# A change to a kernel

A Trainium2 kernel in raw Bass. Each change is traced through the code before it is run; then its result is given, and at the end why.

## The inputs

The reference program's inputs, by name, type and shape:

~~~text
x: float32 [16, 256, 128]
ctx_768: float32 [16, 64, 96]
L0_attn_Wqkv: float32 [384, 128]
L0_attn_Wout: float32 [128, 128]
L0_attn_bout: float32 [128]
L0_xattn_Wq: float32 [128, 128]
L0_xattn_Wk: float32 [96, 128]
L0_xattn_Wv: float32 [96, 128]
L0_xattn_Wo: float32 [128, 128]
L0_xattn_bo: float32 [128]
L0_ffn_gate_w: float32 [64, 128]
L0_ffn_gate_b: float32 [64]
L0_ffn_w1: float32 [64, 88, 128]
L0_ffn_w2: float32 [64, 128, 88]
L0_ffn_w3: float32 [64, 88, 128]
L0_ffn_ws1: float32 [176, 128]
L0_ffn_ws2: float32 [128, 176]
L0_ffn_ws3: float32 [176, 128]
L1_attn_W_qkv: float32 [128, 3072]
L1_attn_b_qkv: float32 [3072]
L1_attn_W_out: float32 [1024, 128]
L1_attn_b_out: float32 [128]
L1_xattn_Wq: float32 [128, 1024]
L1_xattn_Wk: float32 [96, 1024]
L1_xattn_Wv: float32 [96, 1024]
L1_xattn_Wo: float32 [1024, 128]
L1_xattn_bo: float32 [128]
L1_ffn_router_prob: float32 [4, 256, 4]
L1_ffn_norm_w: float32 [128]
L1_ffn_norm_b: float32 [128]
L1_ffn_q_w: float32 [128, 128]
L1_ffn_q_b: float32 [128]
L1_ffn_k_w: float32 [128, 128]
L1_ffn_k_b: float32 [128]
L1_ffn_v_w: float32 [128, 128]
L1_ffn_v_b: float32 [128]
L1_ffn_o_w: float32 [128, 128]
L1_ffn_o_b: float32 [128]
~~~

## The kernel

This version passes the check below. Parts that the changes do not touch are left out, as marked.

~~~python
import numpy as np
import concourse.bass as bass
from concourse import mybir
from contextlib import ExitStack
FP32 = mybir.dt.float32
BF16 = mybir.dt.bfloat16
I32 = mybir.dt.int32
U32 = mybir.dt.uint32
ALU = mybir.AluOpType
ACT = mybir.ActivationFunctionType
AX = mybir.AxisListType
SEQS, T, D = 16, 256, 128
TOK = SEQS * T
CTX, DC = 64, 96
E, TOPK, CAP = 64, 6, 64
FI = 88
EPS = 1e-5
ROUNDS = CAP // 8
XW = D + E
BIG = 3.0e38
AB = (0, 1)
ITERS = SEQS // 2
class Attn:
    def __init__(self, name, heads, dh, ctx=False, causal=None, scale=None):
        self.name, self.heads, self.dh, self.ctx, self.causal = name, heads, dh, ctx, causal
        self.scale = scale
        self.big = dh == 64
        self.per = 32 // dh if not self.big else 0
        self.keys = CTX if ctx else T
L0 = Attn("L0", 16, 8, causal="inf", scale=8.0 ** -0.5)
L0X = Attn("L0X", 8, 16, ctx=True, scale=0.25)
L1 = Attn("L1", 16, 64, causal="add", scale=0.125)
L1X = Attn("L1X", 16, 64, ctx=True, scale=0.125)
L1F = Attn("L1F", 8, 16, scale=float(D) ** -0.5)
NESTED = [(e, D >> e) for e in range(4)]
S_STEPS = {L0: [(jp, kind) for jp in range(2) for kind in ("low", "high0", "high1")],
           L0X: [0], L1: list(range(8)), L1X: [0, 1],
           L1F: [(jp, qtile) for jp in range(2) for qtile in range(2)]}
ROUNDS_T = {L0: 4, L0X: 1, L1: 4, L1X: 2, L1F: 2}
def woven(*rows):
    spread = [((n + 0.5) / len(row), r, step) for r, row in enumerate(rows) for n, step in enumerate(row)]
    return [step for _, _, step in sorted(spread, key=lambda x: x[:2])]
def context_steps(a, s):
    return [("K", a, s, 0), ("CK", a, s, 0), ("V", a, s, 0)]
def project_steps(a, s):
    st = lambda kind, *n: [(kind, a, s, i) for i in n]
    scores = len(S_STEPS[a])
    if a is L1:
        out = st("Q", 0, 1) + st("C", 0) + st("S", 0, 1, 2, 3)
    elif a is L1X:
        out = st("S", 0, 1)
    elif a is L0X:
        out = st("Q", 0) + st("C", 0) + st("S", 0)
    else:
        out = st("Q", 0) + st("C", 0) + st("S", 0) + st("V", 0) + st("S", *range(1, scores))
    return out + st("N", 0)
def head_steps(a, s):
    out = []
    for g in range(ROUNDS_T[a]):
        out += [("T", a, s, g, k) for k in range(2 if a is L1 else 1)]
        if g:
            out.append(("P", a, s, g - 1))
    return out + [("P", a, s, ROUNDS_T[a] - 1)]
def tail_steps(a, s, meanwhile=()):
    if a.big:
        out = [("D", a, s, 0), *meanwhile, ("B", a, s, 0), ("B", a, s, 1), ("W", a, s, 0), ("W", a, s, 1)]
    else:
        out = [("A1", a, s, 0), *meanwhile, ("A2", a, s, 0), ("W", a, s, 0)]
    return out + [("L", a, s, 0)]
def fold_steps():
    return [("KA", "X", 0, i) for i in range(4)] + [("VW", "X", s, i) for s in AB for i in range(2)]
def phase1_streams():
    main = lambda s: project_steps(L0, s) + head_steps(L0, s) + tail_steps(L0, s)
    cross = lambda s: (context_steps(L0X, s) + [("XT", L0X, s, 0)] + project_steps(L0X, s) + head_steps(L0X, s)
                       + tail_steps(L0X, s))
    router = lambda s: ([("XT", "R", s, 0)] + [(k, "R", s, 0) for k in ("R1", "RN", "R2", "R3")]
                        + ([("RL", "R", s, i) for i in range(4)] if s == 1 else []))
    return [main(s) for s in AB] + [cross(s) for s in AB] + [router(s) for s in AB] + [fold_steps()]
def early_steps(s):
    st = lambda kind, *n: [(kind, L1, s, i) for i in n]
    return [("XT", L1, s, 0)] + st("K", 0, 1, 2, 3) + st("Q", 2, 3) + st("C", 1) + st("S", 4, 5, 6, 7)
def phase3_streams():
    front = lambda s: [("Z", "F", s, 0), ("Y", "F", s, 0), ("L", "F", s, 0)] + early_steps(s)
    values = lambda s: [("V", L1, s, i) for i in range(4)]
    main = lambda s: (project_steps(L1, s) + head_steps(L1, s)
                      + tail_steps(L1, s, [("CK", L1X, s, 0)])
                      + [("XT", L1X, s, 0)] + project_steps(L1X, s) + head_steps(L1X, s) + tail_steps(L1X, s)
                      + [("XT", L1F, s, 0)] + project_steps(L1F, s) + head_steps(L1F, s) + tail_steps(L1F, s))
    return [main(s) for s in AB] + [front(s) for s in AB] + [values(s) for s in AB]
TURNS1 = ("A B D A C G B A2 B A C B G D B C B A2 D2 C D2 B A C D G C B D C2 B D G A B C D B E D B A D E D C D A "
          "G B F B F E G F A2 E B A2 E F A F2 G F B A2 B A F B A B A C B3 C G A C2 F")
TURNS3 = ("B3 A3 B D2 A D A D A B D F A D A F B A B A B D A C D3 B C F A C B D A F A B3 C D A E A E B E C B3 D "
          "A2 B2 A2 C B2 D C A C A C B C B2 C B A B A B A B E A B A D A C B2 A2 B A B A2 B2 A2 B A B A B C A B "
          "A B2 A2 B A3 C B C A B4 A B3 A B A B2 A B A B2 A B A4 B A3")
AHEAD1, AHEAD3 = (22, 17, 6, 0, 0, 0, 0), (16, 23, 15, 15, 4, 4)
def interleaved(streams, turns, aheads):
    at = [n % len(stream) for n, stream in zip(aheads, streams)]
    out = []
    for turn in turns.split():
        k = "ABCDEFG".index(turn[0])
        for _ in range(int(turn[1:] or 1)):
            out.append((streams[k][at[k]], 1 if at[k] < aheads[k] else 0))
            at[k] = (at[k] + 1) % len(streams[k])
    assert sorted(map(str, out)) == sorted(str((step, 1 if i < n else 0)) for stream, n in zip(streams, aheads)
                                           for i, step in enumerate(stream))
    return out
UNIT_BANK = (0, 2, 4, 5, 6, 7)
UNITS = len(UNIT_BANK)
RINGS = {"p1": {"Q": (0, 1), "O": (2, 3), "M": (4, 5)},
         "p3": {"Q": (0, 1), "O": (2,), "D": (3,), "M": (4, 5)}}
def fills(step):
    kind, a = step[0], step[1]
    if kind == "S":
        return ["Q"]
    if kind == "T":
        return ["Q"] if a.big else ["Q", "Q"]
    if kind == "P":
        sums = ["D"] if a.big and step[3] == 0 else []
        if a is L1:
            return sums + ["O"]
        if a is L1X:
            return sums
        return ["O"] if step[3] == 0 else []
    if kind == "B":
        return ["Q"]
    if kind in ("D", "L", "C", "CK", "RN", "RL", "Z", "Y") or kind == "W" and step[3]:
        return []
    return ["M"]
def tilings(step):
    kind, a = step[0], step[1]
    narrow = not isinstance(a, Attn) or not a.big
    if kind in ("C", "CK", "D", "L", "RN", "RL", "Z", "Y"):
        return ()
    if kind in ("S", "T") and a in (L0, L1):
        return ((32, 128), (32, 32)) if narrow else ((64, 128), (64, 64))
    if kind in ("S", "T") and a is L1X:
        return ((128, 128),)
    if kind == "T" or kind == "S" and a is L1F:
        return ((32, 128),)
    if kind == "P":
        return {L1: ((128, 64), (128, 32)), L0X: ((128, 64),)}.get(a, ((128, 32),))
    if kind == "N" and narrow:
        return ((128, 32),)
    if kind == "R3":
        return ((64, 64),)
    if kind in ("R2", "VW") or (kind, a) == ("W", L1F):
        return ((128, 64),)
    return ((128, 128),)
def turned(steps):
    out, now = set(), None
    for step in 2 * [step for step, _ in steps]:
        own = tilings(step)
        if len(own) == 2:
            own = own[::-1] if now == own[1] else own
            (out.add if own != tilings(step) else out.discard)(step)
        now = own[-1] if own else now
    return out
class Ledger:
    def __init__(self, tag, steps):
        self.use, self.per, self.ahead = {}, [0] * UNITS, dict(steps)
        self.last = [0] * UNITS
        rings = RINGS[tag]
        turn = {k: 0 for k in rings}
        for step, ahead in steps:
            for i, kind in enumerate(fills(step)):
                ring = rings[kind]
                b = ring[turn[kind] % len(ring)]
                turn[kind] += 1
                self.use[step, i] = (b, self.per[b])
                self.per[b] += 1
                if not ahead:
                    self.last[b] = self.per[b]
    def same_unit(self, fill, other):
        return self.use[fill][0] == self.use[other][0]
def decoder_program(nc, inp, out):
    ctx = ExitStack()
    with ctx:
        def sb(name, shape, dt=FP32):
            return ctx.enter_context(nc.sbuf_tensor(name, shape, dt))
        def sem(name):
            return ctx.enter_context(nc.semaphore(name))
        def pair(name, shape, dt=FP32):
            return [sb(f"{name}{s}", shape, dt) for s in AB]
        flat = lambda t: t.rearrange("p a b -> p (a b)")
        xg = nc.dram_tensor("xg", [TOK, XW], FP32, kind="Internal").ap()
        zd = nc.dram_tensor("zd", [TOK * TOPK, D], FP32, kind="Internal").ap()
        xz = nc.dram_tensor("xz", [TOK, D], FP32, kind="Internal").ap()
        ad = nc.dram_tensor("ad", [SEQS * D, 1024], FP32, kind="Internal").ap()
        vd = nc.dram_tensor("vd", [SEQS * D, 1024], FP32, kind="Internal").ap()
        ident = sb("ident", [128, 128])
        ident_b = sb("ident_b", [128, 128], BF16)
        neg_ident = sb("neg_ident", [128, 128], BF16)
        ident_inf = sb("ident_inf", [128, 128], BF16)
        ident_add = sb("ident_add", [128, 128], BF16)
# ... lines 195 to 341 left out
        def fold_of(h):
            n = 8 * (h // 8) + 4 * (h % 2) + h // 2 % 4
            return fold_k[n // 6][0:DC, 128 * (n % 6):128 * (n % 6) + 128]
        psum = ctx.enter_context(nc.psum_tensor("psum", [128, 8, 512], FP32))
# ... lines 346 to 393 left out
        LAYERS = {"p1": (L0, L0X), "p3": (L1, L1X, L1F)}
        CASTS_K = {L1: 1, L1X: 2, L1F: 3}
        plan = {"p1": interleaved(phase1_streams(), TURNS1, AHEAD1),
                "p3": interleaved(phase3_streams(), TURNS3, AHEAD3)}
        def carry_wait(eng):
            eng.sem_inc(passed, 1)
# ... lines 400 to 404 left out
            def __init__(self, tag, it, later=0):
                self.tag, self.it, self.later, self.y = tag, it, later, sync[tag]
            def at(self, per, n):
                return self.it * per + (self.later * per + n)
            def unit_at(self, step, i, extra):
                b, n = ledger[self.tag].use[step, i]
                per = ledger[self.tag].per[b]
                return self.it * per + ((self.later + 1 - ledger[self.tag].ahead[step]) * per + n + extra)
            def may_fill(self, step, i=0):
                return self.free(step, i), self.unit_at(step, i, 1)
            def filled(self, step, i=0):
                return self.full(step, i), self.unit_at(step, i, 1)
            def drained(self, step, i=0):
                return self.free(step, i), self.unit_at(step, i, 2)
            def follows(self, step, other, i=0, j=0):
                return ledger[self.tag].same_unit((step, i), (other, j))
            def bank(self, step, i=0):
                return psum[:, UNIT_BANK[ledger[self.tag].use[step, i][0]], :]
            def pair(self, step, i=0):
                b = UNIT_BANK[ledger[self.tag].use[step, i][0]]
                return psum[:, b:b + 2, :]
            def full(self, step, i=0):
                return self.y.full[ledger[self.tag].use[step, i][0]]
            def free(self, step, i=0):
                return self.y.free[ledger[self.tag].use[step, i][0]]
            def count(self, steps, step):
                at, ahead = place[self.tag][step]
                body, n = self.it + self.later - ahead, 0
                for other in steps:
                    p, a = place[self.tag][other]
                    n += max(0, min(ITERS, body + a + (1 if p <= at else 0)))
                return n
            def summed(self, which, s):
                last = lambda a: ("W", a, s, 1 if a.big else 0)
                return self.count([last(a) for a in LAYERS[self.tag]], last(which))
            def normed(self, which, s):
                return self.count([("L", a, s, 0) for a in LAYERS[self.tag]], ("L", which, s, 0))
            def attn(self, a, s):
                first = lambda x: ("XT" if x is L1X else "Q", x, s, 0)
                return self.count([first(x) for x in LAYERS[self.tag]], first(a))
            def q_cast(self, a, s):
                cast = lambda x: ("XT" if x is L1X else "C", x, s, 0)
                return self.count([cast(x) for x in LAYERS[self.tag]], cast(a))
            def k_cast(self, a):
                return self.at(1, 1) if self.tag == "p1" else self.at(3, CASTS_K[a])
            def narrow(self, a, s):
                if self.tag == "p3":
                    return self.once()
                steps = {L0: ("C", L0, s, 0), L0X: ("CK", L0X, s, 0)}
                return self.count(list(steps.values()), steps[a])
            def divided(self, a, s):
                return self.once() if self.tag == "p3" else self.count([("A1", x, s, 0) for x in (L0, L0X)], ("A1", a, s, 0))
            def wide(self, a):
                return self.at(2, 1 if a is L1 else 2)
            def before(self):
                return View(self.tag, self.it - 1, self.later)
            def tokens(self, s):
                return tokens_t[2 * (self.it + self.later) + s]
            def once(self):
                return self.at(1, 1)
            def first(self):
                return self.it + self.later == 0
        def previous_x(a):
            return {L0X: L0, "R": L0X, L1X: L1, L1F: L1X}[a]
        def x_source(tag, a, s):
            if a is L1:
                return x_ffn[s]
            if a == "R":
                return xs[s][:, :, 0:D]
            if a is L1F:
                return x_norm[s][:, :, :]
            return x_tok[s][:, :, :]
        def tri_queries(a):
            return 128 if a is L0 else 0
        rows64 = lambda n: slice(64 * n, 64 * n + 64)
        rows32 = lambda n: slice(32 * n, 32 * n + 32)
        def tensor_step(pe, v, step):
# ... lines 482 to 803 left out
            elif kind == "A1":
# ... lines 805 to 811 left out
                last.then_inc(v.full(step), 1)
            elif kind == "A2":
                bank = v.bank(step)
                if not v.follows(step, ("A1", a, s, 0)):
# ... lines 816 to 829 left out
            elif kind == "W":
                whole = ("W", a, s, 0)
                bank = v.bank(whole)
                before = ("B", a, s, step[3]) if a.big else ("A2", a, s, 0)
                if a.big or not v.follows(step, before):
                    pe.wait_ge(*v.drained(before))
# ... lines 836 to 901 left out
            def __init__(self, pe, v):
                self.pe, self.v, self.first, self.count = pe, v, {}, [0] * UNITS
            def leave_out(self, step):
                for i in range(len(fills(step))):
                    unit = ledger[self.v.tag].use[step, i][0]
                    if not self.count[unit]:
                        self.first[unit] = step, i
                    self.count[unit] += 1
            def pass_on(self, unit):
                if self.count[unit]:
                    self.pe.wait_ge(*self.v.may_fill(*self.first[unit]))
                    self.pe.sem_inc(self.v.y.full[unit], self.count[unit])
                    self.pe.sem_inc(self.v.y.free[unit], self.count[unit])
                    self.count[unit] = 0
            def before(self, step):
                for i in range(len(fills(step))):
                    self.pass_on(ledger[self.v.tag].use[step, i][0])
        def scalar_step(act, v, step):
# ... lines 920 to 1012 left out
            elif kind == "P":
# ... lines 1014 to 1018 left out
                elif a is not L1X and g == ROUNDS_T[a] - 1:
                    fill = ("P", a, s, 0), 0
                    act.wait_ge(*v.filled(*fill))
                    copy(heads_of[a][s], v.bank(*fill)).then_inc(v.free(*fill), 1)
            elif kind == "A2":
                act.wait_ge(*v.filled(step))
                copy(att_t[a][s], v.bank(step)[:, 0:256]).then_inc(v.free(step), 1)
# ... lines 1026 to 1045 left out
        def layer_norm_sums(dve, v, s, which, src):
            y = v.y
            for t in range(2):
                last = nc.vector.bn_stats(stats_of[which][s][:, t, :], src[:, t, :])
            last.then_inc(y.stats_ready[s], 1)
            dve.wait_ge(y.stats_ready[s], v.summed(which, s))
            carry_wait(dve)
            for t in range(2):
                last = nc.vector.bn_aggr(moments_of[which][s][:, t, :], stats_of[which][s][:, t, :])
            last.then_inc(y.moments_ready[s], 1)
# ... lines 1056 to 1069 left out
        def vector_step(dve, v, step):
# ... lines 1071 to 1203 left out
                def linked(ins):
                    link[0] += 1
                    ins.then_inc(y.r_link[s], 1)
                    dve.wait_ge(y.r_link[s], v.at(7, link[0]))
                    carry_wait(dve)
# ... lines 1209 to 1262 left out
            elif kind == "Y":
# ... lines 1264 to 1274 left out
                last.then_inc(y.f_moments_ready[s], 1)
        def pool_step(pool, v, step):
            kind, a, s = step[0], step[1], step[2]
            y = v.y
            if kind == "Y":
                pool.wait_ge(y.f_moments_ready[s], v.once())
                nc.gpsimd.tensor_tensor(rstd_f[s][:, :], moments_f[s][:, :, 1], eps[:, 0:2], ALU.add).then_inc(
                    y.f_rstd_ready[s], 1)
                pool.wait_ge(y.f_rstd_ready[s], v.at(2, 1))
                nc.gpsimd.tensor_tensor(rstd_f[s][:, :], rstd_f[s][:, :], power[:, 0:2], ALU.pow).then_inc(
                    y.f_rstd_ready[s], 1)
            if kind == "W" and (step[3] or not a.big):
                which = a
                pool.wait_ge(y.moments_ready[s], v.summed(which, s))
                n = 4 if a is L1X else 2
                if a is L1X:
                    nc.gpsimd.tensor_tensor(rstd_of[which][s][:, 2:4], moments_of[which][s][:, :, 1], scale_v[:, 0:2], ALU.mult).then_inc(
                        y.scaled[s], 1)
                    pool.wait_ge(y.scaled[s], v.once())
                    nc.gpsimd.tensor_tensor(rstd_of[which][s][:, 2:4], rstd_of[which][s][:, 2:4], eps[:, 2:4], ALU.add)
                nc.gpsimd.tensor_tensor(rstd_of[which][s][:, 0:2], moments_of[which][s][:, :, 1], eps[:, 0:2], ALU.add).then_inc(
                    y.eps_added[s], 1)
                pool.wait_ge(y.eps_added[s], v.summed(which, s))
                nc.gpsimd.tensor_tensor(rstd_of[which][s][:, 0:n], rstd_of[which][s][:, 0:n], power[:, 0:n], ALU.pow).then_inc(
                    y.rstd_ready[s], 1)
            if kind == "Q" and step[3] == 0 or (kind, a) == ("XT", L1X):
                if a is L0:
                    pool.wait_ge(y.x_in[s], v.at(32, 32))
                elif a is L1:
                    pool.wait_ge(y.f_x_ready[s], v.once())
                else:
                    pool.wait_ge(y.x_ready[s], v.normed(previous_x(a), s))
                src = x_in[s] if a is L0 else x_ffn[s][:, :, :] if a is L1 else x_tok[s][:, :, :]
                bias = {L0: b0_o, L0X: bx_o, L1: b1_o, L1X: b1x_o}.get(a)
                bias = bf_o[:, :, :] if bias is None else bias[:, :].unsqueeze(1).to_broadcast([128, 2, D])
                add = nc.gpsimd.tensor_tensor
                if a is L1F:
                    add(res_of[a][s], src, bias, ALU.add).then_inc(y.once_added[s], 1)
                    pool.wait_ge(y.once_added[s], v.once())
                    bias = res_of[a][s]
                add(res_of[a][s], src, bias, ALU.add).then_inc(y.res_ready[s], 1)
        def load1(sp, seq, s):
            row = lambda name: inp[name][bass.ds(seq, 1), :, :]
            sp.dma_start(x_in[s], row("x").rearrange("o (t p) d -> p (o t) d", p=128)).then_inc(p1.x_in[s], 16)
            sp.dma_start(xt_in[s], row("xT").rearrange("o d t -> d (o t)")).then_inc(p1.x_in[s], 16)
        def load_context(sp, y, seq, s):
            sp.dma_start(ctx_t[s][:, :, :], inp["ctxT2"][bass.ds(seq, 1), :, :].rearrange(
                "o d (a k) -> d (o a) k", a=2)).then_inc(y.ctx_in[s], 16)
        def load_fold_context(sp, it):
            sp.dma_start(ctx_f[:, :, :], inp["ctxT2"][bass.ds(2 * it, 2), :, 0:CTX].rearrange("s d k -> d s k")).then_inc(
                p1.fold_ctx_in, 16)
        def load_fold_a(sp, seq, s):
            sp.dma_start(a_x[s], ad[bass.ds(seq * D, D), :]).then_inc(p3.fold_in[s], 16)
        def load_fold_v(sp, seq, s):
            sp.dma_start(flat(vw_x[s]), vd[bass.ds(seq * D, D), :]).then_inc(p3.fold_in[s], 16)
        def load3(sp, seq, s):
            sp.dma_start(x3_in[s][:, :, :], xz[bass.ds(seq * T, T), :].rearrange(
                "(t p) w -> p t w", p=128)).then_inc(p3.x_in[s], 16)
        def load_routed(sp, seq, s):
            sp.dma_start(routed[s].rearrange("p t k d -> p t (k d)"), zd[bass.ds(seq * T * TOPK, T * TOPK), :].rearrange(
                "(t p k) d -> p t (k d)", p=128, k=TOPK)).then_inc(p3.routed_in[s], 16)
        def transfer_step(sp, v, step, more):
            kind, a, s = step[0], step[1], step[2]
            y = v.y
            seq = v.it * 2 + (2 * v.later + s)
            if kind == "V" and a in (L0, L0X) and more:
                sp.wait_ge(*v.drained(step))
                if a is L0:
                    sp.wait_ge(y.res_ready[s], v.attn(L0, s))
                    load1(sp, seq + 2, s)
                else:
                    load_context(sp, y, seq + 2, s)
            elif kind == "KA":
                sp.wait_ge(*v.drained(step))
                sp.dma_start(ad[bass.ds(seq * D, 2 * D), 256 * step[3]:256 * step[3] + 256].rearrange("(s p) c -> p s c", p=D),
                             stages[step[3]].rearrange("p (s c) -> p s c", s=2)).then_inc(y.fold_kept, 16)
            elif kind == "VW":
                sp.wait_ge(*v.drained(step))
                sp.dma_start(vd[bass.ds(seq * D, D), 512 * step[3]:512 * step[3] + 512], stages[2 * s + step[3]]).then_inc(
                    y.fold_kept, 16)
                if (s, step[3]) == (1, 1) and more:
                    load_fold_context(sp, v.it + v.later + 1)
            elif kind == "W" and a is L1X and step[3] == 1 and more:
                sp.wait_ge(*v.drained(("W", a, s, 0)))
                load_fold_a(sp, seq + 2, s)
                load_fold_v(sp, seq + 2, s)
            elif kind == "RN":
                sp.wait_ge(y.r_masked[s], v.once())
                sp.dma_start(xg[bass.ds(seq * T, T), :].rearrange("(t p) w -> p t w", p=128), xs[s]).then_inc(
                    y.out_done[s], 16)
            elif kind == "Y" and more:
                sp.wait_ge(y.f_link[s], v.at(3, 1))
                load_routed(sp, seq + 2, s)
            elif kind == "Q" and a is L1 and step[3] == 0 and more:
                sp.wait_ge(*v.drained(("XT", L1, s, 0)))
                sp.wait_ge(y.res_ready[s], v.attn(L1, s))
                load3(sp, seq + 2, s)
            elif kind == "L" and a is L1F:
                sp.wait_ge(y.x_ready[s], v.normed(L1F, s))
                sp.dma_start(out[bass.ds(seq, 1), :, :].rearrange("o (t p) d -> p (o t) d", p=128),
                             x_out[s][:, :, :]).then_inc(y.out_done[s], 16)
        def run_transfers(sp, tag):
            def body(it, aheads, left=ITERS):
                for step, ahead in plan[tag]:
                    if ahead in aheads:
                        transfer_step(sp, View(tag, it, ahead), step, left > ahead + 1)
            body(-1, (1,))
            if tag == "p1":
                sp.wait_ge(tables_out, len(tables))
                sp.dma_start(e_w1, inp["w1T"]).then_inc(w13_in, 16)
            for it in range(ITERS - 2):
                body(it, (0, 1))
            body(ITERS - 2, (0, 1), 2)
            body(ITERS - 1, (0,), 1)
        NB, CHUNKS = 8, 4
        lists = key_list[:, 0:CAP]
        both = summed[0][0:E, 0, :]
        both_b = summed[1][0:E, 0, :]
        final = xt[1][0:E, 0:CAP]
        slot_key, slot_hi, slot_lo, x_row, z_row = [
            x_tok[0][:, 0, 32 * n:32 * n + 32].bitcast(I32) if n < 4 else x_tok[0][:, 1, 0:32].bitcast(I32) for n in range(5)]
        rows_of = lambda t, n, w: t[:, 0:n * w].rearrange("p (n w) -> p n w", w=w)
        e_x = [rows_of(t, 16, XW)[:, 8 * c:8 * c + 8, :] for t in (flat(prob[0][:, :, :]), flat(union_ab[:, :, :])) for c in AB]
        e_y = [flat(qt[c // 2][:, 4 * (c % 2):4 * (c % 2) + 4, :]).rearrange("p (n d) -> p n d", d=D) for c in range(CHUNKS)]
        e_w1 = rows_of(w_late, E, FI)
        e_w3_first = rows_of(flat(prob[1][:, :, :]), 32, FI)
        e_w3 = [e_w3_first[:, 0:16, :], e_w3_first[:, 16:32, :]] + [rows_of(flat(t[:, :, :]), 16, FI) for t in v_big]
        e_w2 = [kt[p][0:FI, :, :].rearrange("p a (b d) -> p (a b) d", d=D) for p in AB]
        e_xt = [flat(kb[p][:, :, :]).bitcast(FP32) for p in AB]
        e_h = [flat(qb[p][0:FI, :, :]).bitcast(FP32) for p in AB]
        score = [x_tok[1][:, 0, 16 * c:16 * c + 8] for c in range(CHUNKS)]
        f_act = [flat(t[0:FI, :, :]) for t in vx]
        f_hid = [t[0:FI, 0:512].rearrange("p (i t) -> p i t", i=2) for t in va]
        F_STORES = (range(0, 7), range(7, 12), range(12, 14), range(14, 16))
        BEFORE_EXPERTS = 5
        LAST_STEPS = BEFORE_EXPERTS + CHUNKS + 1
        f_store = [p for p, seqs in enumerate(F_STORES) for _ in seqs]
        XT_BANK, UP_BANKS, Y_BANK, F_BANKS, Z_BANK = 0, (2, 3, 4), 6, (1, 5), 7
        merged = sem("merged")
        sort_link = sem("sort_link")
        slots_full = sem("slots_full")
        w13_in = sem("w13_in")
        w2_in = [sem(f"w2_in{p}") for p in AB]
        gathered = [sem(f"gathered{c}") for c in range(CHUNKS)]
        scattered = sem("scattered")
        e_xt_full = sem("e_xt_full")
        e_xt_ready = sem("e_xt_ready")
        e_h_full = sem("e_h_full")
        e_act = sem("e_act")
        e_link = sem("e_link")
        e_h_ready = sem("e_h_ready")
        e_y_full = sem("e_y_full")
        e_y_ready = sem("e_y_ready")
        scores_ready = sem("scores_ready")
        f_h_full = sem("f_h_full")
        f_tanh = sem("f_tanh")
        f_link = sem("f_link")
        f_h_ready = sem("f_h_ready")
        f_z_full = sem("f_z_full")
        f_z_out = sem("f_z_out")
        f_stored = [sem(f"f_stored{p}") for p in range(4)]
        p3_ready = sem("p3_ready")
        def expert_steps():
            rest = iter(range(1, SEQS))
            def shared(n):
                out = []
                for k in [k for _, k in zip(range(n), rest)]:
                    out += [("F1", k), ("F2", k - 1)]
                return out
            out = [("F1", 0), ("merge", 0)] + shared(1) + [("slots", 0)] + shared(BEFORE_EXPERTS)
            for c in range(CHUNKS):
                beside = shared(1 if c < CHUNKS - 1 else 0)
                out += [("XT", c, 0), ("XT", c, 1)] + beside[:1] + [("UP", c), ("DOWN", c, 0)] + beside[1:] + [("DOWN", c, 1)]
            return out + shared(SEQS) + [("F2", SEQS - 1)]
        def experts_tensor(pe):
            mm = nc.tensor.matmul
            for b in range(UNITS):
                pe.wait_ge(p1.free[b], ITERS * ledger["p1"].per[b] + ledger["p1"].last[b] + 1)
            for step in expert_steps():
                kind, c = step[0], step[1]
                if kind == "merge":
                    pe.wait_ge(p1.sorted, ITERS * 2 * ROUNDS + 1)
                    for u in AB:
                        last = mm(psum[0:E, Y_BANK, CAP * u:CAP * u + CAP], ident[:, E * u:E * u + E], lists,
                                  start=True, stop=True)
                    last.then_inc(merged, 1)
                elif kind == "slots":
                    pe.wait_ge(sort_link, 2 * ROUNDS - 1)
                    for u in AB:
                        last = mm(psum[64 * u:64 * u + 64, Y_BANK, 0:32], final, ident[0:E, u:E:2], start=True, stop=True)
                    last.then_inc(slots_full, 1)
                elif kind == "F1":
                    if c:
                        pe.wait_ge(f_h_ready, c)
                    for i in range(4):
                        last = mm(psum[0:FI, F_BANKS[i // 2], 256 * (i % 2):256 * (i % 2) + 256], ws13[:, i, :], tokens_t[c],
                                  start=True, stop=True)
                        if i == 1:
                            last.then_inc(f_h_full, 1)
                    last.then_inc(f_h_full, 1)
                elif kind == "F2":
                    pe.wait_ge(f_h_ready, c + 1)
                    if c:
                        pe.wait_ge(f_z_out, c)
                    for t in range(2):
                        z, rows = psum[:, Z_BANK, 128 * t:128 * t + 128], slice(128 * t, 128 * t + 128)
                        for i in AB:
                            mm(z, f_hid[c % 2][:, i, rows], ws2[:, i, :], start=(i == 0), stop=False)
                        last = mm(z, tokens_t[c][:, rows], ident[:, :], start=False, stop=True)
                    last.then_inc(f_z_full, 1)
                elif kind == "XT":
                    if step[2] == 0:
                        pe.wait_ge(gathered[c], 16 * NB)
                    if c or step[2]:
                        pe.wait_ge(e_xt_ready, 2 * c + step[2])
                    for n in range(4):
                        last = nc.tensor.transpose(psum[:, XT_BANK, n * 128:n * 128 + 128],
                                                   e_x[c][:, 4 * step[2] + n, 0:D], ident[:, :])
                    last.then_inc(e_xt_full, 1)
                elif kind == "UP":
                    pe.wait_ge(e_xt_ready, 2 * c + 2)
                    if c == 0:
                        pe.wait_ge(w13_in, 16 * (len(raws) + 4))
                    for n in range(NB):
                        pair = 4 * c + n // 2
                        if n % 2 == 0 and pair >= 3:
                            pe.wait_ge(e_h_ready, pair - 2)
                        bank = psum[:, UP_BANKS[pair % 3], :]
                        for u in AB:
                            xt_u = e_xt[c % 2][:, n * 128 + 64 * u:n * 128 + 64 * u + 64]
                            j = 2 * n + u
                            for k, w in enumerate((e_w1[:, 16 * c + j, :], e_w3[c][:, j, :])):
                                o = 256 * k + (n % 2) * 128 + 64 * u
                                last = mm(bank[0:FI, o:o + 64], w, xt_u, start=True, stop=True)
                        if n % 2 == 1:
                            last.then_inc(e_h_full, 1)
# ... lines 1511 to 1524 left out
        def experts_scalar(act):
            for step in expert_steps():
                kind, c = step[0], step[1]
                if kind == "F1":
                    act.wait_ge(f_h_full, 2 * c + 1)
                    nc.scalar.activation(f_act[c % 2], psum[0:FI, F_BANKS[0], :], ACT.Tanh, scale=0.5).then_inc(f_tanh, 1)
                elif kind == "F2":
                    act.wait_ge(f_z_full, c + 1)
                    nc.scalar.copy(tokens_t[c], psum[:, Z_BANK, 0:256]).then_inc(f_z_out, 1)
# ... lines 1534 to 1540 left out
                        act.wait_ge(e_h_full, pair + 1)
                        if c >= 2 and q == 0:
                            act.wait_ge(e_y_full, 2 * c - 2)
                        nc.scalar.activation(e_h[c % 2][:, 256 * q:256 * q + 256], psum[0:FI, UP_BANKS[pair % 3], 0:256],
                                             ACT.Tanh, scale=0.5).then_inc(e_act, 1)
        def prepare_tables(part):
            ms, cp, ts, fused = nc.vector.memset, nc.vector.tensor_copy, nc.vector.tensor_scalar, nc.vector.scalar_tensor_tensor
            if part == 0:
                ts(ident_add[:, :], ident[:, :], 320.0, None, ALU.mult)
                for u in AB:
                    cp(ones_x[rows64(u), :, :], ones_g[rows64(u), u, :, :])
            elif part < 3:
                s = part - 1
                for r in (0, 64):
                    for j in range(2):
                        ts(shift[s][r:r + 32, j, 0:128], ident[r:r + 32, r + 31:r + 32].to_broadcast([32, 128]), -250.0, None,
                           ALU.mult)
                ms(shift_big[s], 0.0)
            elif part == 3:
                for u in range(2):
                    cp(masks[:, u, 0:256].rearrange("p (n k) -> p n k", n=2),
                       tri_s[:, 2 * u, :].unsqueeze(1).to_broadcast([128, 2, 128]))
                ms(masks[:, :, 256:384], -250.0)
            elif part < 6:
                r = 64 * (part - 4)
                low, high = slice(r, r + 32), slice(r + 32, r + 64)
                row = ident[low, r + 31:r + 32].unsqueeze(2).to_broadcast([32, 4, 128])
                fused(sel_m[low], row, 320.0, sel_h[low, 0:4, :], ALU.mult, ALU.add)
                cp(sel_m[high], sel_h[high, 0:4, :])
        def experts_vector(dve):
            ts, fused, tt = nc.vector.tensor_scalar, nc.vector.scalar_tensor_tensor, nc.vector.tensor_tensor
            links = [0]
            def linked(ins):
                links[0] += 1
                ins.then_inc(sort_link, 1)
                dve.wait_ge(sort_link, links[0])
            for step in expert_steps():
                kind, c = step[0], step[1]
                if kind == "merge":
                    dve.wait_ge(merged, 1)
                    cur, spare = psum[0:E, Y_BANK, 0:2 * CAP], [both_b, both]
                    for r in range(ROUNDS):
                        top = final[:, 8 * r:8 * r + 8]
                        linked(nc.vector.max(top, cur))
                        if r < ROUNDS - 1:
                            nxt = spare[r % 2]
                            linked(nc.vector.match_replace(nxt, top, cur, 0.0))
                            cur = nxt
                elif kind == "slots":
                    dve.wait_ge(slots_full, 1)
                    linked(nc.vector.tensor_copy(slot_key, psum[:, Y_BANK, 0:32]))
                    ts(slot_hi, slot_key, 3, None, ALU.arith_shift_right)
                    linked(ts(slot_lo, slot_key, 7, None, ALU.bitwise_and))
                    linked(ts(slot_key, slot_hi, -1.0, float(TOK), ALU.mult, ALU.add))
                    ts(x_row, slot_key, float(TOK - 1), None, ALU.min)
                    linked(ts(slot_key, slot_key, float(TOPK), None, ALU.mult))
                    linked(tt(z_row, slot_key, slot_lo, ALU.add))
                elif kind == "F1":
                    h1, h3 = [psum[0:FI, b, :] for b in F_BANKS]
                    hid = flat(f_hid[c % 2])
                    dve.wait_ge(f_tanh, c + 1)
                    if c >= 2:
                        dve.wait_ge(f_z_full, c - 1)
                    fused(hid, f_act[c % 2], 1.0, h1, ALU.add, ALU.mult).then_inc(f_link, 1)
                    dve.wait_ge(f_link, c + 1)
                    dve.wait_ge(f_h_full, 2 * c + 2)
                    fused(hid, hid, 0.5, h3, ALU.mult, ALU.mult).then_inc(f_h_ready, 1)
                    if c >= LAST_STEPS:
                        prepare_tables(c - LAST_STEPS)
                elif kind == "XT" and step[2] == 0:
                    dve.wait_ge(gathered[c], 16 * NB)
                    for u in AB:
                        rows, first = slice(64 * u, 64 * u + 64), D + 16 * c + u
                        of = e_x[c][rows, :, :].rearrange("p n w -> p (n w)")
                        last = nc.vector.tensor_copy(score[c][rows, :], of[:, first:first + 7 * (XW + 2) + 1:XW + 2])
                    last.then_inc(scores_ready, 1)
                elif kind == "UP":
                    for q in range(4):
                        pair = 4 * c + q
                        bank = psum[0:FI, UP_BANKS[pair % 3], :]
                        h = e_h[c % 2][:, 256 * q:256 * q + 256]
                        dve.wait_ge(e_act, pair + 1)
                        fused(h, h, 1.0, bank[:, 0:256], ALU.add, ALU.mult).then_inc(e_link, 1)
                        dve.wait_ge(e_link, pair + 1)
                        fused(h, h, 0.5, bank[:, 256:512], ALU.mult, ALU.mult).then_inc(e_h_ready, 1)
                elif kind == "DOWN":
                    n = slice(4 * step[2], 4 * step[2] + 4)
                    dve.wait_ge(scores_ready, c + 1)
                    dve.wait_ge(e_y_full, 2 * c + step[2] + 1)
                    tt(e_y[c][:, n, :], psum[:, Y_BANK, :].rearrange("p (n d) -> p n d", n=4),
                       score[c][:, n].unsqueeze(2).to_broadcast([128, 4, D]), ALU.mult).then_inc(e_y_ready, 1)
        def experts_pool(pool):
            pool.wait_ge(sort_link, 2 * ROUNDS + 4)
            pool.wait_ge(zeroed, 24 * 16)
            for q in AB:
                pool.wait_ge(p1.out_done[q], ITERS * 16 + 1)
            pool.wait_ge(p1.fold_kept, 128 * ITERS)
            for c in range(CHUNKS):
                for n in range(NB):
                    j = NB * c + n
                    pool.indirect_dma_start(
                        out=e_x[c][:, n, :], out_offset=None, in_=xg[:, :],
                        in_offset=bass.IndirectOffsetOnAxis(ap=x_row[:, j:j + 1].bitcast(U32), axis=0),
                    ).then_inc(gathered[c], 16)
            for c in range(CHUNKS):
                for n in range(NB):
                    j = NB * c + n
                    if n % 4 == 0:
                        pool.wait_ge(e_y_ready, 2 * c + n // 4 + 1)
                    pool.indirect_dma_start(
                        out=zd[:, :], out_offset=bass.IndirectOffsetOnAxis(ap=z_row[:, j:j + 1].bitcast(U32), axis=0),
                        in_=e_y[c][:, n, :], in_offset=None, bounds_check=TOK * TOPK - 1, oob_is_err=False,
                    ).then_inc(scattered, 16)
        def experts_transfers(sp):
            for q in AB:
                sp.wait_ge(p1.r_keyed[q], ITERS)
            sp.dma_start(e_w3_first, inp["w3T"][:, 0:32, :]).then_inc(w13_in, 16)
            for p in AB:
                sp.dma_start(e_w2[p], inp["w2T"][:, 16 * p:16 * p + 16, :]).then_inc(w2_in[p], 16)
            for p in AB:
                sp.dma_start(e_w3[2 + p], inp["w3T"][:, 32 + 16 * p:48 + 16 * p, :]).then_inc(w13_in, 16)
            for dst, name in late3:
                sp.dma_start(dst, dram(name)).then_inc(weights_in, 16)
            for step in expert_steps():
                kind, c = step[0], step[1]
                if kind == "F2":
                    sp.wait_ge(f_z_out, c + 1)
                    sp.dma_start(xz[c * T:c * T + T, :].rearrange("(t p) w -> p t w", p=128),
                                 tokens_t[c].rearrange("p (t w) -> p t w", t=2)).then_inc(f_stored[f_store[c]], 16)
                    if c == LAST_STEPS - 1:
                        sp.wait_ge(p1.fold_kept, 128 * ITERS)
                        sp.wait_ge(e_h_full, 4 * CHUNKS)
                        sp.wait_ge(f_stored[0], 16 * len(F_STORES[0]))
                        for s in AB:
                            load3(sp, s, s)
                            load_fold_a(sp, s, s)
                        load_fold_v(sp, 0, 0)
                        sp.dma_start(w1_o, dram("L1_Wout")).then_inc(weights_in, 16)
                    if c == SEQS - 4:
                        sp.wait_ge(scattered, 4 * 16 * NB)
                        for s in sorted(AB, key=lambda s: place["p3"]["Z", "F", s, 0]):
                            load_routed(sp, s, s)
                        sp.wait_ge(f_stored[1], 16 * len(F_STORES[1]))
                        load_fold_v(sp, 1, 1)
                        sp.dma_start(b1_v, dram("b1_v")).then_inc(weights_in, 16)
                elif kind == "UP" and c == 2:
                    sp.wait_ge(e_h_full, 4 * c + 4)
                    sp.dma_start(w1_qkv, dram("L1_Wqkv")).then_inc(weights_in, 16)
                elif kind == "DOWN" and step[2] == 1 and c < 2:
                    sp.wait_ge(e_y_full, 2 * c + 2)
                    sp.dma_start(e_w2[c], inp["w2T"][:, 32 + 16 * c:48 + 16 * c, :]).then_inc(w2_in[c], 16)
        loads1 = [(b0_o[:, :], "L0_bout"), (wx_o, "L0_Wo")]
        loads1 += [(w0_o[64 * u:64 * u + 64, :], ("L0_Wout", u)) for u in range(2)]
        loads1 += [(wx_q[:, :], "L0_Wq"), (wx_kv[:, 0:128], "L0_Wk"), (wx_kv[:, 128:256], "L0_Wv"),
                   (bx_o[:, :], "L0_bo"), (gate_w[:, :], "gate_w"), (gate_b[:, :], "gate_b"),
                   (token_key, "token_key"), (ws13[:, :, :], "ws13"), (ws2[:, :, :], "ws2")]
        small3 = [(b1_qk[:, :], "b1_qk"), (b1_o[:, :], "L1_bout"), (b1x_o[:, :], "L1_bo"), (bf_cols[:, :], "bf_cols")]
        late3 = [(wf_qkv[:, 0:128], "q_w"), (wf_qkv[:, 128:256], "k_w"), (wf_qkv[:, 256:384], "v_w"), (bf_v[:, :], "v_b")]
        wide3 = [(w1_qkv, "L1_Wqkv"), (b1_v, "b1_v"), (w1_o, "L1_Wout")]
        raws = [(raw_k, "L1_Wk"), (raw_q, "L1_Wq"), (raw_v, "L1_Wv"), (raw_o, "L1_Wo")]
        stage = flat(prob[0][:, 0:2, :]).rearrange("p (n c) -> p n c", c=128)
        consts = [(ident[:, :], "ident"), (tri, "tri"), (head_mask[:, :], "head_mask"),
                  (ones_g[:, :, :, :], "ones_g"), (stage, "spread_b"), (part_cols[:, :], "part_cols"),
                  (upper[:, :], "upper")]
        tri_x = flat(prob[0][:, 4:6, :]).rearrange("p (x k) -> p x k", x=4)
        moved = [(own_head[r:r + 32, :], inp["ident"][r:r + 32, r:r + 16]) for r in range(0, 128, 32)]
        moved += [(tri_x[rows32(n), x, :], inp["tri"][rows32(n ^ x)]) for x in range(1, 4) for n in range(4)]
        consts_in = sem("consts_in")
        first_in = sem("first_in")
        weights1_in = sem("weights1_in")
        columns_set = sem("columns_set")
        masks_made = sem("masks_made")
        cleared = sem("cleared")
        def dram(name):
            if isinstance(name, tuple):
                return inp[name[0]].rearrange("(j u e) o -> u j e o", u=2, e=16)[name[1]]
            if name in ("L1_Wout", "L1_Wo"):
                return inp[name].rearrange("(c p) o -> p c o", p=128)
            return inp[name]
        tables = [("turn", raw, turned, i) for raw, turned in ((raw_k, turned_k), (raw_q, turned_q), (raw_v, turned_v)) for i in AB]
        tables += [("keys", None, None, i) for i in range(4)] + [("values", None, u, i) for u in AB for i in AB]
        def tables_tensor(pe):
            pe.wait_ge(w13_in, 16 * len(raws))
            for b in (4, 5):
                pe.wait_ge(p1.free[b], ledger["p1"].per[b] + 1)
            for n, (what, raw, of, i) in enumerate(tables):
                bank = psum[:, UNIT_BANK[4 + n % 2], :]
                if n >= 2:
                    pe.wait_ge(tables_out, n - 1)
                for j in range(4):
                    if what == "turn":
                        k = raw.shape[0]
                        last = nc.tensor.transpose(bank[:, 128 * j:128 * j + k], raw[:, 512 * i + 128 * j:512 * i + 128 * j + 128],
                                                   ident[0:k, 0:k])
                        continue
                    h = 8 * (i // 2) + 2 * j + i % 2 if what == "keys" else 8 * i + 2 * j + of
                    left, right = (turned_k, turned_q) if what == "keys" else (turned_v, raw_o)
                    r, c = rows64(h % 2), h // 2
                    last = nc.tensor.matmul(bank[0:DC, 128 * j:128 * j + 128], left[r, c, :], right[r, c, :], start=True, stop=True)
                last.then_inc(tables_full, 1)
            pe.wait_ge(tables_out, len(tables))
# ... lines 1742 to 1819 left out
        def _(pe):
            pe.wait_ge(first_in, 16)
            run_phase(pe, "p1", tensor_step, tables_tensor)
            experts_tensor(pe)
            pe.wait_ge(p3_ready, 1)
            run_phase(pe, "p3", tensor_step)
        @block.scalar
        def _(act):
            for dst, src in moved:
                act.dma_start(dst, src).then_inc(consts_in, 16)
            act.wait_ge(first_in, 16)
            nc.scalar.activation(warm[:, :], w0_qkv[:, 0:1], ACT.Exp)
            act.wait_ge(columns_set, 2)
            run_phase(act, "p1", scalar_step, tables_scalar)
            experts_scalar(act)
            act.wait_ge(p3_ready, 1)
            run_phase(act, "p3", scalar_step)
# ... lines 1837 to 1883 left out
        @block.gpsimd
        def _(pool):
            nc.gpsimd.memset(eps[:, 0:2], EPS)
            nc.gpsimd.memset(eps[:, 2:4], EPS * EPS)
# ... lines 1888 to 1895 left out
            copy = nc.gpsimd.tensor_copy
            pool.wait_ge(consts_in, 16 * (len(consts) + len(moved)))
            copy(sel_h[:, :, :], own_head[:, :].unsqueeze(2).to_broadcast([128, 16, 128]))
            copy(ident_b[:, :], ident[:, :])
            copy(upper_b[:, :], upper[:, :])
            copy(spread_b[:, :, :], stage).then_inc(tables_ready, 1)
            pool.wait_ge(weights1_in, 16 * len(loads1))
            run_phase(pool, "p1", pool_step)
            experts_pool(pool)
            pool.wait_ge(p3_ready, 1)
            for p in range(4):
                pool.wait_ge(f_stored[p], 16 * len(F_STORES[p]))
            run_phase(pool, "p3", pool_step)
def constants():
    c = {}
# ... lines 1911 to 1954 left out
def kernel(**inputs):
# ... lines 1956 to 1960 left out
    for name, a in {**laid_out(given), **constants()}.items():
        a = np.ascontiguousarray(a)
        arrays[f"in_{name}"] = a
        args[name] = nc.dram_tensor(f"in_{name}", a.shape, mybir.dt.from_np(a.dtype), kind="ExternalInput").ap()
    out = nc.dram_tensor("out", (SEQS, T, D), FP32, kind="ExternalOutput").ap()
# ... lines 1966 to 1969 left out
~~~

## The check

Each version is built for the chip and then run in the instruction-level simulator with its race detector on. The run must end, and the outputs must be finite and agree with the reference within bounds. A version can fail by a data race, a semaphore race, a deadlock, NaN or inf, wrong values, a read of memory that it has not written, or a refusal by the build. The simulator fills memory that was never written with NaN and refuses most reads of bytes that still belong to an earlier tile.

## Change 1, to the kernel above

~~~diff
--- before.py
+++ after.py
@@ -1407,6 +1407,7 @@
         f_hid = [t[0:FI, 0:512].rearrange("p (i t) -> p i t", i=2) for t in va]
         F_STORES = (range(0, 7), range(7, 12), range(12, 14), range(14, 16))
         BEFORE_EXPERTS = 5
+        OUTSTANDING = 2
         LAST_STEPS = BEFORE_EXPERTS + CHUNKS + 1
         f_store = [p for p, seqs in enumerate(F_STORES) for _ in seqs]
         XT_BANK, UP_BANKS, Y_BANK, F_BANKS, Z_BANK = 0, (2, 3, 4), 6, (1, 5), 7
@@ -1638,6 +1639,9 @@
             for c in range(CHUNKS):
                 for n in range(NB):
                     j = NB * c + n
+                    if j >= OUTSTANDING:
+                        back = j - OUTSTANDING
+                        pool.wait_ge(gathered[back // NB], 16 * (back % NB) + 16)
                     pool.indirect_dma_start(
                         out=e_x[c][:, n, :], out_offset=None, in_=xg[:, :],
                         in_offset=bass.IndirectOffsetOnAxis(ap=x_row[:, j:j + 1].bitcast(U32), axis=0),
~~~

### Trace

1. The diff, in order.
 - Hunk one adds the Python constant `OUTSTANDING = 2` beside `BEFORE_EXPERTS`. It touches no buffer, bank or semaphore.
 - Hunk two adds, in the gather loop of `experts_pool`, a wait on `gathered[back // NB]` for `16 * (back % NB) + 16`, with `back = j - 2`, once `j >= 2`. Shapes, destinations and indices of the gathers stay.

2. Is the name in scope? `OUTSTANDING` is bound in the same function body as `NB, CHUNKS = 8, 4` and before `experts_pool` is called, and `j = NB * c + n` is set on the line above its use. `back` stays between 0 and 29, so `back // NB` indexes 0..3 of the four semaphores in `gathered`. This closes.

3. The waits by hand.
 - `j=0` and `j=1`: no wait; two gathers are issued, each with `.then_inc(gathered[0], 16)`.
 - `j=2`: `back=0`, wait `gathered[0] >= 16`.
 - `j=3`: `back=1`, wait `gathered[0] >= 32`.
 - `j=8`: `back=6`, wait `gathered[0] >= 112`.
 - `j=9`: `back=7`, wait `gathered[0] >= 128`.
 - `j=10`: `back=8`, wait `gathered[1] >= 16`.
 - `j=31`: `back=29`, 29 // 8 = 3 and 29 % 8 = 5, wait `gathered[3] >= 96`.

4. Can a threshold be out of reach, so that the pool queue stops? Each wait asks for at most as many increments as gathers already issued on that semaphore: at `j=2`, 32 are coming and 16 are asked; at `j=9`, 128 are coming and 128 are asked; at `j=31`, seven gathers of chunk 3 (24..30) give 112 and 96 are asked. The increments come from DMAs that wait on nothing later in the pool queue. The consumers wait for `16 * NB`, and the scatter loop's `e_y_ready` waits still come after all 32 gathers, as before. No cycle appears.

5. Does each wait identify the gather it names? At `j=2` the wait is meant for gather 0, but gather 1 has been issued with no wait in between and also adds to `gathered[0]`. The Trainium skill's page "DMA: Bandwidth & Descriptors" says that a DMA's 16 is made of +1 writes from SDMA engines that finish independently, and that with two DMAs in flight on one semaphore a wait for the earlier one can pass on the later one's early completions. So `gathered[0] >= 16` can be met by ten increments of gather 0 and six of gather 1, or some other mix.

6. Does the one queue order the two gathers? Both are issued from the pool queue. The same page states that two DMAs through the same engine and queue are not ordered in their writes, and that nothing orders DMAs across the 16 engines. Pool issue order therefore does not make gather 0's increments precede those of gather 1.

7. How far does this extend? At `j=3`, the 32 can be met while gather 2, issued after the previous wait, is also adding to `gathered[0]`; gather 1 need not be complete. At `j=8`, 112 is asked while gathers 6 and 7 may both be in flight. At `j=9`, 128 is the full total of `gathered[0]`, and gather 8 uses `gathered[1]`, so that wait is exact. At `j=10`, 16 on `gathered[1]` is asked with gathers 8 and 9 both issued, and the ambiguity returns. Seven of the eight thresholds per chunk are partial, apart from chunk 3, whose last two are never waited on.

8. How do the other DMA waits compare? `pe.wait_ge(gathered[c], 16 * NB)` and `dve.wait_ge(gathered[c], 16 * NB)` ask for whole totals, as does `sp.wait_ge(scattered, 4 * 16 * NB)`. `f_stored` is divided into four semaphores, so that `16 * len(F_STORES[0])` is the whole of its own one. None of these printed waits stops part-way through a set of increments in flight; most of the added ones do.

9. Could the ambiguity damage data? The added wait protects no read: the readers of `e_x` still wait for 128, the gathers write disjoint `[:, n, :]` rows, and `x_row` is covered by `pool.wait_ge(sort_link, 2 * ROUNDS + 4)`. Hence no data race and no wrong value follows.

10. Weighing. Scope, reach, deadlock and values close. What remains is the first added wait, `gathered[0] >= 16` at `j=2`, which unordered increments of two gathers can meet; it is present on every schedule, since gather 1 is always issued before it. The forecast is that the race detector refuses the version for a semaphore race there.

Verdict before the run: it fails with a semaphore race (chance of passing: 8 in 100).

### Result

The version failed with a semaphore race.

~~~text
SemaphoreRace: Pool (I-23131) waits for semaphore $225 gathered0 >= 16, which can be met by Pool (I-23125) (incremented it to 16) and also by Pool (I-23128) (incremented it to 32): on hardware the wait may pass after either.
~~~

## Trying a fix

Step 5 found this: the message's 16 on `gathered0` is the wait at `j=2`, I-23125 and I-23128 are likely gathers 0 and 1. A repair must count every gather already issued on the semaphore; waiting once per pair does so without new semaphores or consumer changes.

~~~diff
--- before.py
+++ after.py
@@ -1640,6 +1640,6 @@
                 for n in range(NB):
                     j = NB * c + n
-                    if j >= OUTSTANDING:
-                        back = j - OUTSTANDING
+                    if j and j % OUTSTANDING == 0:
+                        back = j - 1
                         pool.wait_ge(gathered[back // NB], 16 * (back % NB) + 16)
                     pool.indirect_dma_start(
~~~

At `j=2` the wait asks for 32 with exactly gathers 0 and 1 issued; at `j=8` it asks for 128. Since `NB` is even, no pair straddles two semaphores, so every threshold is the full issued total and later increments follow the wait. At most two gathers stay outstanding. Every count is reachable and the consumers' 128 is unchanged. The remaining risk is a second fault hidden behind the first, which seems small. Chance of passing: 94 in 100.

The patched version passed the check.

The run confirms that waiting once per pair clears the semaphore race; the patched version was not run on a chip. The patch cures the fault and keeps at most two gathers outstanding, but gives up the sliding window: gather 2 now follows both gathers 0 and 1. That each wait counts its whole group relies on `OUTSTANDING` dividing `NB`: with 3, the wait at `j=9` would count gather 8 but not 6 and 7.

## Why change 1 failed

A wait may leave an increment uncounted if that increment is ordered after the wait or after the increments counted; gather 1's is neither. The Trainium skill's DMA page supplies the ground: engines finish independently. Before the change the gathers had no throttle, and both printed readers asked for the whole 128.

On a chip the wait could pass early, but the printed code shows no data harmed; only the intended limit of two would fail to hold (not run).

The trace in hindsight. The forecast was right, and by the true cause. Steps 5 and 6 decided it and hold: the first shows the mixed count, the second closes the escape through queue order. Recounted: `j=9` asks 128, `j=10` asks 16 on `gathered[1]`, and `j=31` gives `back=29` and asks 96 of 112 issued, all as written. The result confirms the first ambiguous wait; the later partial thresholds in step 7 follow from the same code, but the message does not reach them. The patched version's pass supports step 4's method, since its own waits are also reachable, and shows no second fault behind the first. Step 9's unharmed data rests on the printed lines, since no run tested the partial waits past the race. Step 9 also takes it that the left-out lines hold no other reader of `e_x`; the semaphore race itself leans on no left-out line.

To carry over. When a change adds a wait on a DMA semaphore, list the DMAs already issued on that semaphore: a threshold below their whole total does not show which of them have finished, unless the increments it leaves out are ordered after those it counts. Issue from one queue does not give that order.
